# A change to a kernel

A Trainium2 kernel in raw Bass. Each change is traced through the code before it is run; then its result is given, and at the end why.

## The inputs

From the reference program:

~~~python
kernel_name = 'mk_flamingo_gated_d2_seqx_r8_1dc51c'
~~~

The reference program's inputs, by name, type and shape:

~~~text
x: float32 [4, 256, 128]
ctx_1024: float32 [4, 256, 128]
g_xattn: float32 [2]
g_ffn: float32 [2]
L0_xattn_Wq: float32 [128, 128]
L0_xattn_Wk: float32 [128, 128]
L0_xattn_Wv: float32 [128, 128]
L0_xattn_gru_wih: float32 [384, 128]
L0_xattn_gru_whh: float32 [384, 128]
L0_xattn_gru_bih: float32 [384]
L0_xattn_gru_bhh: float32 [384]
L0_xattn_slot_norm_w: float32 [128]
L0_xattn_input_norm_w: float32 [128]
L0_ffn_gate_w: float32 [8, 128]
L0_ffn_We: float32 [8, 128, 128]
L1_xattn_Wq: float32 [128, 64]
L1_xattn_bq: float32 [64]
L1_xattn_Wk: float32 [128, 64]
L1_xattn_bk: float32 [64]
L1_xattn_Wv: float32 [128, 64]
L1_xattn_bv: float32 [64]
L1_xattn_Wo: float32 [1024, 128]
L1_xattn_bo: float32 [128]
L1_ffn_W1: float32 [8, 128, 512]
L1_ffn_b1: float32 [8, 512]
L1_ffn_W2: float32 [8, 512, 128]
L1_ffn_b2: float32 [8, 128]
L1_ffn_Wr: float32 [128, 8]
L1_ffn_br: float32 [8]
~~~

## The kernel

This version passes the check below. Parts that the changes do not touch are left out, as marked.

~~~python
import concourse.bass as bass
from concourse import mybir
from contextlib import ExitStack
def flamingo_gated_two_layer_kernel(
    nc: bass.Bass,
    x_in: bass.AP, ctx_in: bass.AP, g_xattn: bass.AP, g_ffn: bass.AP,
    a0_Wq: bass.AP, a0_Wk: bass.AP, a0_Wv: bass.AP,
    gru_wih: bass.AP, gru_whh: bass.AP, gru_bih: bass.AP, gru_bhh: bass.AP,
    slot_norm_w: bass.AP, input_norm_w: bass.AP,
    f0_gate_w: bass.AP, f0_We: bass.AP,
    a1_Wq: bass.AP, a1_bq: bass.AP, a1_Wk: bass.AP, a1_bk: bass.AP,
    a1_Wv: bass.AP, a1_bv: bass.AP, a1_Wo: bass.AP, a1_bo: bass.AP,
    f1_W1: bass.AP, f1_b1: bass.AP, f1_W2: bass.AP, f1_b2: bass.AP,
    f1_Wr: bass.AP, f1_br: bass.AP,
    out: bass.AP,
):
    f32 = mybir.dt.float32
    f32r = mybir.dt.float32r
    u32 = mybir.dt.uint32
    ALU = mybir.AluOpType
    ACT = mybir.ActivationFunctionType
    AX_X = mybir.AxisListType.X
    B, S, D = x_in.shape
    T = B * S
    P = 128
    NT = T // P
    HT = NT // 2
    HW = HT * P
    BH = B // 2
    MT = S // P
    G3 = 3
    NE = f0_We.shape[0]
    DH = a1_Wq.shape[1]
    NHEAD = a1_Wo.shape[0] // DH
    HID = f1_W1.shape[2]
    NC = HID // P
    ITERS = 3
    SCALE = float(D) ** -0.5
    QSCALE = float(DH) ** -0.5
    RMS_EPS, LN_EPS = 1e-6, 1e-5
    R_BIH, R_BHH, R_SW, R_IW = 0, 3, 6, 7
    NROW_A = 8
    R_BQ, R_BK, R_BV, R_B1 = 0, 1, 2, 3
    R_B2 = R_B1 + NE * NC
    R_GW = R_B2 + NE
    NROW = R_GW + NE
# ... lines 47 to 52 left out
    with ctx:
        def sb(name, shape, dt=f32):
            return ctx.enter_context(nc.sbuf_tensor(name, shape, dt))
        def sem(name):
            return ctx.enter_context(nc.semaphore(name))
        ident = sb("ident", [P, P])
        neg_half = sb("neg_half", [P, NT])
        ones = sb("ones", [P, 1])
        iota8 = sb("iota8", [P, NE])
        rows_a = sb("rows_a", [NROW_A, P])
        vec_a = sb("vec_a", [P, NROW_A])
# ... lines 64 to 70 left out
        bq_s = sb("bq_s", [DH, 1])
# ... lines 72 to 76 left out
        pn_tok = sb("pn_tok", [P, NT, D])
        pnT = sb("pnT", [P, T])
        kqT = sb("kqT", [P, T])
        wq0 = sb("wq0", [P, D])
        wk0 = sb("wk0", [P, D])
        wv0 = sb("wv0", [P, D])
        wih = sb("wih", [P, G3, D])
        whh = sb("whh", [P, G3, D])
        mq = sb("mq", [P, D])
        wihT = sb("wihT", [P, G3 * D])
        whhT = sb("whhT", [P, G3 * D])
        gxw = sb("gxw", [P, G3 * D])
# ... lines 89 to 109 left out
        slots = sb("slots", [P, T])
        sq = sb("sq", [P, T])
        sn = sb("sn", [P, T])
        mse = sb("mse", [P, NT])
        rst = sb("rst", [P, NT])
        neg_max = sb("neg_max", [P, NT])
        row_sum = sb("row_sum", [P, NT])
        row_inv = sb("row_inv", [P, NT])
        E = sb("E", [P, NT, S])
        pv = sb("pv", [P, NT, D + 1])
        su = sb("su", [P, NT])
        siv = sb("siv", [P, NT])
        upd_tok = sb("upd_tok", [P, NT, D])
        updT = sb("updT", [P, T])
        tr = sb("tr", [P, T])
        tz = sb("tz", [P, T])
        rg = sb("rg", [P, T])
        t1 = sb("t1", [P, T])
        t2 = sb("t2", [P, T])
        nn = sb("nn", [P, T])
        dd = sb("dd", [P, T])
# ... lines 131 to 136 left out
        pT1 = [rg, dd]
# ... lines 138 to 165 left out
        NH = 4
# ... lines 167 to 170 left out
        PS = ctx.enter_context(nc.psum_tensor("PS", [P, 8, 512], f32))
        SC = PS[:, 0:4, :].rearrange("p (h b) c -> p h b c", h=2)
        R_, Z_, XN_, HN_ = 4, 5, 6, 7
        gates_dram = nc.dram_tensor("gates_dram", [NE, T], f32, kind="Internal").ap()
        ld_wv0 = sem("ld_wv0")
        ld_x, ld_c, ld_rows, ld_gate = sem("ld_x"), sem("ld_c"), sem("ld_rows"), sem("ld_gate")
        ld_qkv0, ld_gru, ld_a1, ld_f0 = sem("ld_qkv0"), sem("ld_gru"), sem("ld_a1"), sem("ld_f0")
# ... lines 178 to 181 left out
        vecA_ps, vecA_ready = sem("vecA_ps"), sem("vecA_ready")
# ... lines 183 to 185 left out
        mq_ps, mq_ready, wT_ps, wT_ready, gxw_ps, gxw_ready = (sem(n) for n in (
            "mq_ps", "mq_ready", "wT_ps", "wT_ready", "gxw_ps", "gxw_ready"))
        css_ready, cse_ready, crs_ready, pn_ready = sem("css_ready"), sem("cse_ready"), sem("crs_ready"), sem("pn_ready")
        pnT_ps, pnT_ready, kq_ps, kq_ready = sem("pnT_ps"), sem("pnT_ready"), sem("kq_ps"), sem("kq_ready")
# ... lines 190 to 198 left out
        slots_ready, sq_ready, ms_ps, mse_ready, rst_ready, rb_ps, sn_ready = (sem(n) for n in (
            "slots_ready", "sq_ready", "ms_ps", "mse_ready", "rst_ready", "rb_ps", "sn_ready"))
        score_ps, max_ready, exp_ready, pv_ready, upd_ps, upd_tok_ready, updT_ps, updT_ready = (sem(n) for n in (
            "score_ps", "max_ready", "exp_ready", "pv_ready", "upd_ps", "upd_tok_ready", "updT_ps", "updT_ready"))
        gr_ps, gn_ps, gz_ps, tr_ready, tz_ready, cand_in, cand_ready = (sem(n) for n in (
            "gr_ps", "gn_ps", "gz_ps", "tr_ready", "tz_ready", "cand_in", "cand_ready"))
        dve_step, dve_loop, res_ready = sem("dve_step"), sem("dve_loop"), sem("res_ready")
# ... lines 206 to 215 left out
        def cols(h):
            return slice(h * HW, (h + 1) * HW)
        def tiles(h):
            return slice(h * HT, (h + 1) * HT)
        def tiled(ap, n=HT):
            return ap.rearrange("p (t d) -> p t d", t=n)
        def row(v):
            return v.rearrange("(a d) -> a d", a=1)
# ... lines 224 to 281 left out
        def _(pool):
# ... lines 283 to 285 left out
            pool.memset(neg_half[:, :], -0.5).then_inc(consts, 1)
# ... lines 287 to 298 left out
            def slot_rstd(n, h):
                pool.wait_ge(mse_ready, n)
                pool.tensor_tensor(rst[:, tiles(h)], mse[:, tiles(h)], neg_half[:, 0:HT],
                                   ALU.pow).then_inc(rst_ready, 1)
# ... lines 303 to 307 left out
            pool.tensor_tensor(we0l[:, :, :], we0[:, :, :], we0h[:, :, :].bitcast(f32), ALU.subtract).then_inc(we0_ready, 1)
            pool.tensor_tensor(wrl[:, :], wr1[:, :], wrh[:, :].bitcast(f32), ALU.subtract).then_inc(we0_ready, 1)
            def slot_trip(it):
                slot_rstd(2 * it + 2, 1)
                slot_rstd(2 * it + 3, 0)
            slot_trip(0)
# ... lines 314 to 322 left out
            def token_rstd(k):
                for h in range(2):
                    pool.wait_ge(ln_var[k], h + 1)
                    pool.tensor_tensor(rs[:, k, tiles(h)], ve[:, k, tiles(h)], neg_half[:, 0:HT],
                                       ALU.pow).then_inc(ln_rstd[k], 1)
# ... lines 328 to 359 left out
        def _(act):
# ... lines 361 to 376 left out
            for h, bank in ((0, HN_), (1, R_)):
                act.wait_ge(kq_ps, h + 1)
                act.activation(kqT[:, cols(h)], PS[:, bank, :], ACT.Copy,
                               scale=vec_a[:, R_SW:R_SW + 1]).then_inc(kq_ready, 1)
            for n, (bank, dst) in enumerate(((XN_, whhT), (Z_, wihT))):
                act.wait_ge(wT_ps, n + 1)
                act.activation(dst[:, :], PS[:, bank, 0:G3 * D], ACT.Copy).then_inc(wT_ready, 1)
            def square_slots(n, h):
                act.wait_ge(slots_ready, n)
                act.activation(sq[:, cols(h)], slots[:, cols(h)], ACT.Square).then_inc(sq_ready, 1)
            def slot_exp(n, h):
                act.wait_ge(max_ready, n)
                for j in range(HT):
                    t = h * HT + j
                    last = act.activation(E[:, t, :], SC[:, h, j // MT, (j % MT) * S:(j % MT + 1) * S],
                                          ACT.Exp, bias=neg_max[:, t:t + 1], accum_out=row_sum[:, t:t + 1])
                last.then_inc(exp_ready, 1)
            def copy_updates(n, h):
                act.wait_ge(updT_ps, n)
                act.activation(updT[:, cols(h)], PS[:, XN_, :], ACT.Copy).then_inc(updT_ready, 1)
            def gates(n, h):
                act.wait_ge(gr_ps, n)
                act.activation(tr[:, cols(h)], PS[:, R_, :], ACT.Tanh, scale=0.5,
                               bias=b_gate[:, 0:1]).then_inc(tr_ready, 1)
                act.wait_ge(gz_ps, n)
                act.activation(tz[:, cols(h)], PS[:, Z_, :], ACT.Tanh, scale=0.5,
                               bias=b_gate[:, 1:2]).then_inc(tz_ready, 1)
                act.wait_ge(cand_in, n)
                act.activation(nn[:, cols(h)], t2[:, cols(h)], ACT.Tanh,
                               bias=vec_a[:, R_BIH + 2:R_BIH + 3]).then_inc(cand_ready, 1)
            act.wait_ge(bias_ready, 1)
            def slot_trip(it):
                square_slots(2 * it + 2, 1)
                slot_exp(2 * it + 1, 0)
                copy_updates(2 * it + 1, 0)
                slot_exp(2 * it + 2, 1)
                gates(2 * it + 1, 0)
                copy_updates(2 * it + 2, 1)
                square_slots(2 * it + 3, 0)
                gates(2 * it + 2, 1)
            slot_trip(0)
# ... lines 418 to 428 left out
            def norm_high(k, h):
                act.wait_ge(ln_back[k], h + 1)
                act.activation(xh[:, cols(h)], PS[:, 2 * h + 1, :], ACT.Copy).then_inc(xh_ready, 1)
            def keys1(h):
                act.wait_ge(kT1_ps, h + 1)
                act.activation(kT1[:, cols(h)], PS[0:DH, 6 + h, :], ACT.Identity,
                               bias=vec[0:DH, R_BK:R_BK + 1]).then_inc(kT1_ready, 1)
            def values1(n, h):
                act.wait_ge(vo1_ps, n)
                act.activation(vo1[:, tiles(h), :], tiled(PS[:, 4 + h, :]), ACT.Copy,
                               scale=tg[:, 1:2]).then_inc(vo1_ready, 1)
# ... lines 440 to 490 left out
        def _(dve):
            steps = [0]
            def link(ins):
                steps[0] += 1
                ins.then_inc(dve_step, 1)
                dve.wait_ge(dve_step, steps[0])
            def ln_stats(k, h):
                for j in range(HT):
                    last = dve.bn_stats(st[:, k, h * HT + j, :], x_tok[:, h * HT + j, :])
                link(last)
                for j in range(HT):
                    last = dve.bn_aggr(mv[:, k, h * HT + j, :], st[:, k, h * HT + j, :])
                link(last)
                dve.tensor_scalar_add(ve[:, k, tiles(h)], mv[:, k, tiles(h), 1], LN_EPS).then_inc(ln_var[k], 1)
            def ln_normalise(k, h):
                dve.wait_ge(ln_rstd[k], h + 1)
                for j in range(HT):
                    t = h * HT + j
                    last = dve.tensor_scalar(xn_tok[:, t, :], x_tok[:, t, :], mv[:, k, t, 0:1], rs[:, k, t:t + 1],
                                             ALU.subtract, ALU.mult)
                last.then_inc(ln_norm[k], 1)
            def norm_low(k, h, n):
                dve.wait_ge(xh_ready, n)
                dve.tensor_tensor(xl[:, cols(h)], PS[:, 2 * h + 1, :], xh[:, cols(h)].bitcast(f32),
                                  ALU.subtract).then_inc(xl_ready, 1)
# ... lines 516 to 534 left out
            dve.tensor_scalar_mul(b_gate[:, :], b_sum[:, :], 0.5).then_inc(bias_ready, 1)
            def slot_ms(n, h):
                dve.wait_ge(ms_ps, n)
                dve.tensor_scalar(mse[:, tiles(h)], SC[:, h, 0, 0:HT], 1.0 / D, RMS_EPS,
                                  ALU.mult, ALU.add).then_inc(mse_ready, 1)
            def slot_norm(n, h):
                dve.wait_ge(rb_ps, n)
                dve.tensor_tensor(sn[:, cols(h)], SC[:, h, 1, :], slots[:, cols(h)], ALU.mult).then_inc(sn_ready, 1)
            slot_ms(1, 0)
            slot_norm(1, 0)
            dve.wait_ge(gxw_ps, 1)
            dve.tensor_scalar(gxw[:, :], PS[:, R_, 0:G3 * D], vec_a[:, R_IW:R_IW + 1], None,
                              ALU.mult).then_inc(gxw_ready, 1)
            LOOP_STEPS = 2 * 7
            def slot_trip(it):
                k = [0]
                def loop_link(ins):
                    k[0] += 1
                    ins.then_inc(dve_loop, 1)
                    dve.wait_ge(dve_loop, LOOP_STEPS * it + k[0])
                def slot_max(n, h):
                    dve.wait_ge(score_ps, n)
                    dve.tensor_reduce(neg_max[:, tiles(h)], SC[:, h, :, :].rearrange("p b (m k) -> p (b m) k", m=MT),
                                      AX_X, ALU.max, negate=True).then_inc(max_ready, 1)
                def slot_values(n, h):
                    dve.wait_ge(exp_ready, n)
                    loop_link(dve.reciprocal(row_inv[:, tiles(h)], row_sum[:, tiles(h)]))
                    inv = row_inv[:, tiles(h)].rearrange("p (t a) -> p t a", a=1)
                    dve.tensor_copy(pv[:, tiles(h), D:D + 1], inv)
                    dve.tensor_tensor(pv[:, tiles(h), 0:D], pn_tok[:, tiles(h), :],
                                      inv.to_broadcast([P, HT, D]), ALU.mult).then_inc(pv_ready, 1)
                def scale_updates(n, h):
                    dve.wait_ge(upd_ps, n)
                    u = SC[:, h, :, 0:MT * (D + 1)].rearrange("p b (t c) -> p b t c", c=D + 1)
                    s_u = su[:, tiles(h)].rearrange("p (b t a) -> p b t a", b=BH, a=1)
                    loop_link(dve.tensor_scalar_add(s_u, u[:, :, :, D:D + 1], RMS_EPS))
                    loop_link(dve.reciprocal(siv[:, tiles(h)], su[:, tiles(h)]))
                    dve.tensor_tensor(upd_tok[:, tiles(h), :].rearrange("p (b t) d -> p b t d", b=BH),
                                      u[:, :, :, 0:D],
                                      siv[:, tiles(h)].rearrange("p (b t a) -> p b t a", b=BH, a=1)
                                      .to_broadcast([P, BH, MT, D]), ALU.mult).then_inc(upd_tok_ready, 1)
                def candidate(n, h):
                    c = cols(h)
                    dve.wait_ge(tr_ready, n)
                    loop_link(dve.tensor_scalar(rg[:, c], tr[:, c], 0.5, 0.5, ALU.mult, ALU.add))
                    dve.wait_ge(gn_ps, n)
                    loop_link(dve.scalar_tensor_tensor(t1[:, c], PS[:, HN_, :], vec_a[:, R_BHH + 2:R_BHH + 3],
                                                       rg[:, c], ALU.add, ALU.mult))
                    dve.tensor_tensor(t2[:, c], PS[:, XN_, :], t1[:, c], ALU.add).then_inc(cand_in, 1)
                def new_slots(n, h):
                    c = cols(h)
                    dve.wait_ge(cand_ready, n)
                    loop_link(dve.tensor_tensor(dd[:, c], slots[:, c], nn[:, c], ALU.subtract))
                    loop_link(dve.scalar_tensor_tensor(t1[:, c], tz[:, c], 1.0, dd[:, c], ALU.add, ALU.mult))
                    dve.scalar_tensor_tensor(slots[:, c], t1[:, c], 0.5, nn[:, c],
                                             ALU.mult, ALU.add).then_inc(slots_ready, 1)
                slot_max(2 * it + 1, 0)
                slot_values(2 * it + 1, 0)
                slot_ms(2 * it + 2, 1)
                scale_updates(2 * it + 1, 0)
                slot_norm(2 * it + 2, 1)
                slot_max(2 * it + 2, 1)
                slot_values(2 * it + 2, 1)
                candidate(2 * it + 1, 0)
                new_slots(2 * it + 1, 0)
                scale_updates(2 * it + 2, 1)
                slot_ms(2 * it + 3, 0)
                slot_norm(2 * it + 3, 0)
                candidate(2 * it + 2, 1)
                new_slots(2 * it + 2, 1)
                assert k[0] == LOOP_STEPS
            slot_trip(0)
# ... lines 607 to 628 left out
            def per_tile(ap, h):
                return ap[:, tiles(h)].rearrange("p (t a) -> p t a", a=1).to_broadcast([P, HT, NE])
# ... lines 631 to 714 left out
            def gate_output(n, s, h, first=False):
                y = PS[:, 4 + 2 * s + h, :]
                dst = acc if first else ygated
                dve.scalar_tensor_tensor(dst[:, cols(h)], y, b2s[s][:, 0:1], wbc[s][:, cols(h)],
                                         ALU.add, ALU.mult).then_inc(y1_gated, 1)
                if not first:
                    dve.wait_ge(y1_gated, 2 * n - 1 + h)
                    dve.tensor_tensor(acc[:, cols(h)], acc[:, cols(h)], ygated[:, cols(h)],
                                      ALU.add).then_inc(y1_added, 1)
# ... lines 724 to 747 left out
        def _(pe):
            def transposes(bank, src, h):
                for j in range(HT):
                    last = pe.transpose(bank[:, j * P:(j + 1) * P], src(h * HT + j), ident[:, :])
                return last
# ... lines 753 to 755 left out
            pe.wait_ge(ld_rows_a, 16 * len(row_loads_a))
            pe.transpose(PS[:, HN_, 0:NROW_A], rows_a[:, :], ident[0:NROW_A, 0:NROW_A]).then_inc(vecA_ps, 1)
            for h in range(2):
                pe.wait_ge(ln_norm[0], h + 1)
                transposes(PS[:, 2 * h, :], lambda t: xn_tok[:, t, :], h).then_inc(ln_back[0], 1)
            for h in range(2):
                pe.wait_ge(pn_ready, h + 1)
                transposes(PS[:, 2 * h + 1, :], lambda t: pn_tok[:, t, :], h).then_inc(pnT_ps, 1)
            def slot_ms(n, h):
                pe.wait_ge(sq_ready, n)
                for j in range(HT):
                    t = h * HT + j
                    last = pe.matmul(SC[:, h, 0, j:j + 1], sq[:, t * P:(t + 1) * P], ones[:, :], start=True, stop=True)
                last.then_inc(ms_ps, 1)
            def slot_rstd_rows(n, h):
                pe.wait_ge(rst_ready, n)
                for j in range(HT):
                    t = h * HT + j
                    last = pe.transpose(SC[:, h, 1, j * P:(j + 1) * P], rst[:, t:t + 1].to_broadcast([P, P]), ident[:, :])
                last.then_inc(rb_ps, 1)
            slot_ms(1, 0)
            pe.wait_ge(ld_gru, 32)
            for n, (bank, w) in enumerate(((XN_, whh), (Z_, wih))):
                for g in range(G3):
                    last = pe.transpose(PS[:, bank, g * D:(g + 1) * D], w[:, g, :], ident[:, :])
                last.then_inc(wT_ps, 1)
            pe.wait_ge(pnT_ready, 1)
            slot_rstd_rows(1, 0)
            pe.wait_ge(mq_ready, 1)
            pe.wait_ge(vecA_ready, 1)
            for h, bank in ((0, HN_), (1, R_)):
                pe.wait_ge(pnT_ready, h + 1)
                pe.matmul(PS[:, bank, :], mq[:, :], pnT[:, cols(h)], start=True, stop=True).then_inc(kq_ps, 1)
            pe.wait_ge(kq_ready, 2)
            pe.wait_ge(wT_ready, 2)
            pe.wait_ge(ld_wv0, 16)
            pe.matmul(PS[:, R_, 0:G3 * D], wv0[:, :], wihT[:, :], start=True, stop=True).then_inc(gxw_ps, 1)
            def slot_scores(n, h):
                pe.wait_ge(sn_ready, n)
                for j in range(HT):
                    t = h * HT + j
                    b = t // MT
                    last = pe.matmul(SC[:, h, j // MT, (j % MT) * S:(j % MT + 1) * S], kqT[:, t * P:(t + 1) * P],
                                     sn[:, b * S:(b + 1) * S], start=True, stop=True)
                last.then_inc(score_ps, 1)
            def slot_updates(n, h):
                pe.wait_ge(pv_ready, n)
                for b in range(BH):
                    for kt in range(MT):
                        for m in range(MT):
                            t = h * HT + b * MT + m
                            last = pe.matmul(SC[:, h, b, kt * (D + 1):(kt + 1) * (D + 1)],
                                             E[:, t, kt * P:(kt + 1) * P], pv[:, t, :],
                                             start=(m == 0), stop=(m == MT - 1))
                last.then_inc(upd_ps, 1)
            def updates_to_columns(n, h):
                pe.wait_ge(upd_tok_ready, n)
                pe.wait_ge(cand_in, n - 1)
                transposes(PS[:, XN_, :], lambda t: upd_tok[:, t, :], h).then_inc(updT_ps, 1)
            def state_gates(n, h, gates):
                c = cols(h)
                if R_ in gates:
                    pe.wait_ge(slots_ready, n)
                    pe.wait_ge(tr_ready, n - 1)
                    pe.matmul(PS[:, R_, :], whhT[:, 0:D], slots[:, c], start=True, stop=False)
                if Z_ in gates:
                    pe.wait_ge(tz_ready, n - 1)
                    pe.matmul(PS[:, Z_, :], whhT[:, D:2 * D], slots[:, c], start=True, stop=False)
                if HN_ in gates:
                    pe.wait_ge(cand_in, n - 1)
                    pe.matmul(PS[:, HN_, :], whhT[:, 2 * D:3 * D], slots[:, c], start=True, stop=True)
            def update_reset(n, h):
                pe.wait_ge(updT_ready, n)
                pe.matmul(PS[:, R_, :], gxw[:, 0:D], updT[:, cols(h)], start=False, stop=True).then_inc(gr_ps, 1)
            def update_rest(n, h):
                c = cols(h)
                pe.matmul(PS[:, XN_, :], gxw[:, 2 * D:3 * D], updT[:, c], start=True, stop=True).then_inc(gn_ps, 1)
                pe.matmul(PS[:, Z_, :], gxw[:, D:2 * D], updT[:, c], start=False, stop=True).then_inc(gz_ps, 1)
            def slot_trip(it):
                slot_scores(2 * it + 1, 0)
                if isinstance(it, int):
                    pe.wait_ge(gxw_ready, 1)
                state_gates(2 * it + 1, 0, (R_, Z_, HN_))
                slot_ms(2 * it + 2, 1)
                slot_updates(2 * it + 1, 0)
                slot_rstd_rows(2 * it + 2, 1)
                updates_to_columns(2 * it + 1, 0)
                slot_scores(2 * it + 2, 1)
                update_reset(2 * it + 1, 0)
                update_rest(2 * it + 1, 0)
                slot_updates(2 * it + 2, 1)
                state_gates(2 * it + 2, 1, (R_, Z_))
                updates_to_columns(2 * it + 2, 1)
                state_gates(2 * it + 2, 1, (HN_,))
                slot_ms(2 * it + 3, 0)
                update_reset(2 * it + 2, 1)
                slot_rstd_rows(2 * it + 3, 0)
                update_rest(2 * it + 2, 1)
            slot_trip(0)
# ... lines 855 to 872 left out
            def tokens_to_columns(k, h):
                pe.wait_ge(ln_norm[k], h + 1)
                transposes(PS[:, 2 * h + 1, :], lambda t: xn_tok[:, t, :], h).then_inc(ln_back[k], 1)
            def exact_product(bank, x_parts, w_parts):
                (xhi, xlo), (whi, wlo) = x_parts, w_parts
                pe.matmul(bank, xhi, whi, start=True, stop=False)
                pe.matmul(bank, xhi, wlo, start=False, stop=False)
                return pe.matmul(bank, xlo, whi, start=False, stop=True)
# ... lines 881 to 943 left out
            def router_logits():
                pe.wait_ge(xl_ready, 4)
                for t in range(NT):
                    c = slice(t * P, (t + 1) * P)
                    last = exact_product(PS[:, 4, t * NE:(t + 1) * NE], (xh[:, c], xl[:, c]), (wrh[:, :], wrl[:, :]))
                last.then_inc(lg1_ps, 1)
            def gate_columns():
                pe.wait_ge(gw1_ready, 1)
                for t in range(NT):
                    last = pe.transpose(PS[0:NE, 6 + t // HT, (t % HT) * P:(t % HT + 1) * P], gw1[:, t, :], ident[:, :])
                last.then_inc(gT1_ps, 1)
            def up(i, u):
                s, c = (u // NC) % 2, u % NC
                k = slice(c * P, (c + 1) * P)
                if c == 0:
                    pe.wait_ge(w1_ready, 2 * i + u // NC + 1)
                if not (isinstance(i, int) and 2 * NC * i + u < 2):
                    pe.wait_ge(hl_ready, 2 * NC * i + u - 1)
                for w, x, start, stop in ((w1h, xh, True, False), (w1h, xl, False, False), (w1l, xh, False, True)):
                    for h in range(2):
                        last = pe.matmul(PS[:, 2 * (u % 2) + h, :], w[s][:, k], x[:, cols(h)], start=start, stop=stop)
                last.then_inc(w1_ps, 1)
# ... lines 966 to 980 left out
            LAG = 2
            def expert_pair(i, last_pair):
                for u in range(2 * NC):
                    if u + LAG < 2 * NC or not last_pair:
                        up(i, u + LAG)
                    down(i, u)
# ... lines 987 to 999 left out
_INS = ["x", "ctx_1024", "g_xattn", "g_ffn", "L0_xattn_Wq", "L0_xattn_Wk", "L0_xattn_Wv",
# ... lines 1001 to 1005 left out
def kernel(**inputs):
# ... lines 1007 to 1012 left out
    for name in _INS:
        a = _np.ascontiguousarray(inputs[name])
        arrays[f"in_{name}"] = a
        args.append(nc.dram_tensor(f"in_{name}", a.shape, _mybir.dt.from_np(a.dtype), kind="ExternalInput").ap())
    shape = arrays["in_x"].shape
    args.append(nc.dram_tensor("out_x", shape, _mybir.dt.float32, kind="ExternalOutput").ap())
# ... lines 1019 to 1022 left out
~~~

## The check

Each version is built for the chip and then run in the instruction-level simulator with its race detector on. The run must end, and the outputs must be finite and agree with the reference within bounds. A version can fail by a data race, a semaphore race, a deadlock, NaN or inf, wrong values, a read of memory that it has not written, or a refusal by the build. The simulator fills memory that was never written with NaN and refuses most reads of bytes that still belong to an earlier tile. The race detector takes semaphore waits and drains, with what follows from them, as order. Queue order serves between TensorE's matmuls and transposes, except in the row-tile case below; on another engine it does not order a compute instruction's write after an earlier compute instruction's read, whatever the distance. It also counts as data races, when nothing orders them, two engines on one PSUM bank and 32-partition quadrant, reads included; two matmuls from different row tiles of one tiling mode into one bank and quadrant; and two Pool instructions in which different Q7 cores both read or both write the same 16 partitions, the cores being counted from each operand's start partition. A wait on an engine's compute instruction covers its earlier compute instructions. Most reads of SBUF or PSUM bytes last written under another tensor's name are refused, padding included.

## Change 1, to the kernel above

~~~diff
--- before.py
+++ after.py
@@ -58,6 +58,7 @@
         ident = sb("ident", [P, P])
         neg_half = sb("neg_half", [P, NT])
         ones = sb("ones", [P, 1])
+        inv_d = sb("inv_d", [P, 1])
         iota8 = sb("iota8", [P, NE])
         rows_a = sb("rows_a", [NROW_A, P])
         vec_a = sb("vec_a", [P, NROW_A])
@@ -68,6 +69,7 @@
         br_bc = sb("br_bc", [P, NE])
         b_gate = sb("b_gate", [P, 2])
         b_sum = sb("b_sum", [P, 2])
+        b_hn = sb("b_hn", [P, 1])
         bq_s = sb("bq_s", [DH, 1])
         bo_bc = sb("bo_bc", [P, D])
         bias_row = sb("bias_row", [P, D])
@@ -123,18 +125,19 @@
         updT = sb("updT", [P, T])
         tr = sb("tr", [P, T])
         tz = sb("tz", [P, T])
-        rg = sb("rg", [P, T])
+        hn = sb("hn", [P, T])
+        zg = sb("zg", [P, T])
+        zs = sb("zs", [P, T])
         t1 = sb("t1", [P, T])
         t2 = sb("t2", [P, T])
         nn = sb("nn", [P, T])
-        dd = sb("dd", [P, T])
         xn_tok = sb("xn_tok", [P, NT, D])
         xnT = sn
         ctxT = pnT
         kT1 = nn[0:DH, :]
         qT1 = sq[0:DH, :]
         vo1 = updT[:, :].rearrange("p (t d) -> p t d", t=NT)
-        pT1 = [rg, dd]
+        pT1 = [hn, zg]
         acc = t1
         odd_acc = sb("odd_acc", [P, NT, D])
         lg = sb("lg", [P, NT, NE])
@@ -202,7 +205,9 @@
             "score_ps", "max_ready", "exp_ready", "pv_ready", "upd_ps", "upd_tok_ready", "updT_ps", "updT_ready"))
         gr_ps, gn_ps, gz_ps, tr_ready, tz_ready, cand_in, cand_ready = (sem(n) for n in (
             "gr_ps", "gn_ps", "gz_ps", "tr_ready", "tz_ready", "cand_in", "cand_ready"))
-        dve_step, dve_loop, res_ready = sem("dve_step"), sem("dve_loop"), sem("res_ready")
+        ghn_ps, cand_state = sem("ghn_ps"), sem("cand_state")
+        hn_ready, zg_ready, zs_ready = sem("hn_ready"), sem("zg_ready"), sem("zs_ready")
+        dve_step, dve_loop = sem("dve_step"), sem("dve_loop")
         lg0_ps, dl_ready, ed_ready, gw0_ready, y0_ps, y0_read, y0_sum = (sem(n) for n in (
             "lg0_ps", "dl_ready", "ed_ready", "gw0_ready", "y0_ps", "y0_read", "y0_sum"))
         q1_ps, q1_ready, s1_ps, max1_ready, exp1_ready, p1_ready, pT1_ps, pT1_ready, o1_ps = (sem(n) for n in (
@@ -283,6 +288,7 @@
             pool.memset(rows[:, :], 0.0).then_inc(rows_clear, 1)
             pool.memset(ident[:, :], 0.0).then_inc(id_clear, 1)
             pool.memset(ones[:, :], 1.0)
+            pool.memset(inv_d[:, :], 1.0 / D)
             pool.memset(neg_half[:, :], -0.5).then_inc(consts, 1)
             pool.wait_ge(id_clear, 1)
             pool.affine_select(out=ident[:, :], in_=ident[:, :], compare_op=ALU.not_equal, fill=1.0,
@@ -307,10 +313,16 @@
             pool.wait_ge(we0_high, 2)
             pool.tensor_tensor(we0l[:, :, :], we0[:, :, :], we0h[:, :, :].bitcast(f32), ALU.subtract).then_inc(we0_ready, 1)
             pool.tensor_tensor(wrl[:, :], wr1[:, :], wrh[:, :].bitcast(f32), ALU.subtract).then_inc(we0_ready, 1)
-            def slot_trip(it):
+            def keep_slots(n, h):
+                pool.wait_ge(zg_ready, n)
+                pool.tensor_tensor(zs[:, cols(h)], zg[:, cols(h)], slots[:, cols(h)], ALU.mult).then_inc(zs_ready, 1)
+            def slot_trip(it, first=False):
+                if not first:
+                    slot_rstd(2 * it + 1, 0)
                 slot_rstd(2 * it + 2, 1)
-                slot_rstd(2 * it + 3, 0)
-            slot_trip(0)
+                keep_slots(2 * it + 1, 0)
+                keep_slots(2 * it + 2, 1)
+            slot_trip(0, True)
             pool.wait_ge(ld_a1, 64)
             n, k = NHEAD, 0
             while n > 1:
@@ -378,43 +390,69 @@
                 act.wait_ge(kq_ps, h + 1)
                 act.activation(kqT[:, cols(h)], PS[:, bank, :], ACT.Copy,
                                scale=vec_a[:, R_SW:R_SW + 1]).then_inc(kq_ready, 1)
-            for n, (bank, dst) in enumerate(((XN_, whhT), (Z_, wihT))):
+            for n, (bank, dst) in enumerate(((Z_, wihT), (XN_, whhT))):
                 act.wait_ge(wT_ps, n + 1)
                 act.activation(dst[:, :], PS[:, bank, 0:G3 * D], ACT.Copy).then_inc(wT_ready, 1)
             def square_slots(n, h):
                 act.wait_ge(slots_ready, n)
                 act.activation(sq[:, cols(h)], slots[:, cols(h)], ACT.Square).then_inc(sq_ready, 1)
-            def slot_exp(n, h):
-                act.wait_ge(max_ready, n)
-                for j in range(HT):
-                    t = h * HT + j
-                    last = act.activation(E[:, t, :], SC[:, h, j // MT, (j % MT) * S:(j % MT + 1) * S],
+            def slot_exp(n, h, b):
+                act.wait_ge(max_ready, 2 * n - 1 + b)
+                for m in range(MT):
+                    t = h * HT + b * MT + m
+                    last = act.activation(E[:, t, :], SC[:, h, b, m * S:(m + 1) * S],
                                           ACT.Exp, bias=neg_max[:, t:t + 1], accum_out=row_sum[:, t:t + 1])
                 last.then_inc(exp_ready, 1)
-            def copy_updates(n, h):
-                act.wait_ge(updT_ps, n)
-                act.activation(updT[:, cols(h)], PS[:, XN_, :], ACT.Copy).then_inc(updT_ready, 1)
-            def gates(n, h):
+            def state_candidate(n, h):
+                act.wait_ge(ghn_ps, n)
+                act.activation(hn[:, cols(h)], PS[:, HN_, :], ACT.Identity, scale=0.5,
+                               bias=b_hn[:, 0:1]).then_inc(hn_ready, 1)
+            def copy_updates(n, h, b):
+                c = slice(h * HW + b * S, h * HW + (b + 1) * S)
+                act.wait_ge(updT_ps, 2 * n - 1 + b)
+                act.activation(updT[:, c], SC[:, h, b, 0:S], ACT.Copy).then_inc(updT_ready, 1)
+            def reset_gate(n, h):
                 act.wait_ge(gr_ps, n)
                 act.activation(tr[:, cols(h)], PS[:, R_, :], ACT.Tanh, scale=0.5,
                                bias=b_gate[:, 0:1]).then_inc(tr_ready, 1)
+            def update_gate(n, h):
                 act.wait_ge(gz_ps, n)
                 act.activation(tz[:, cols(h)], PS[:, Z_, :], ACT.Tanh, scale=0.5,
                                bias=b_gate[:, 1:2]).then_inc(tz_ready, 1)
+                act.wait_ge(tz_ready, n)
+                act.activation(zg[:, cols(h)], tz[:, cols(h)], ACT.Copy, scale=0.5, bias=0.5).then_inc(zg_ready, 1)
+            def candidate_tanh(n, h):
                 act.wait_ge(cand_in, n)
                 act.activation(nn[:, cols(h)], t2[:, cols(h)], ACT.Tanh,
                                bias=vec_a[:, R_BIH + 2:R_BIH + 3]).then_inc(cand_ready, 1)
             act.wait_ge(bias_ready, 1)
-            def slot_trip(it):
-                square_slots(2 * it + 2, 1)
-                slot_exp(2 * it + 1, 0)
-                copy_updates(2 * it + 1, 0)
-                slot_exp(2 * it + 2, 1)
-                gates(2 * it + 1, 0)
-                copy_updates(2 * it + 2, 1)
-                square_slots(2 * it + 3, 0)
-                gates(2 * it + 2, 1)
-            slot_trip(0)
+            def slot_trip(it, first=False):
+                a, b = 2 * it + 1, 2 * it + 2
+                if not first:
+                    square_slots(a, 0)
+                    state_candidate(a, 0)
+                square_slots(b, 1)
+                slot_exp(a, 0, 0)
+                slot_exp(a, 0, 1)
+                if first:
+                    act.wait_ge(gxw_ps, 1)
+                    act.activation(gxw[:, :], PS[:, XN_, 0:G3 * D], ACT.Copy,
+                                   scale=vec_a[:, R_IW:R_IW + 1]).then_inc(gxw_ready, 1)
+                    state_candidate(a, 0)
+                state_candidate(b, 1)
+                copy_updates(a, 0, 0)
+                slot_exp(b, 1, 0)
+                copy_updates(a, 0, 1)
+                slot_exp(b, 1, 1)
+                reset_gate(a, 0)
+                update_gate(a, 0)
+                copy_updates(b, 1, 0)
+                candidate_tanh(a, 0)
+                copy_updates(b, 1, 1)
+                reset_gate(b, 1)
+                update_gate(b, 1)
+                candidate_tanh(b, 1)
+            slot_trip(0, True)
             with act.Fori(1, ITERS) as it:
                 slot_trip(it)
             act.wait_ge(ld_gate, 32)
@@ -532,78 +570,89 @@
                                   crs[:, tiles(h)].rearrange("p (t a) -> p t a", a=1).to_broadcast([P, HT, D]),
                                   ALU.mult).then_inc(pn_ready, 1)
             link(dve.tensor_tensor(b_sum[:, :], vec_a[:, R_BIH:R_BIH + 2], vec_a[:, R_BHH:R_BHH + 2], ALU.add))
+            dve.tensor_scalar_mul(b_hn[:, :], vec_a[:, R_BHH + 2:R_BHH + 3], 0.5)
             dve.tensor_scalar_mul(b_gate[:, :], b_sum[:, :], 0.5).then_inc(bias_ready, 1)
             def slot_ms(n, h):
                 dve.wait_ge(ms_ps, n)
-                dve.tensor_scalar(mse[:, tiles(h)], SC[:, h, 0, 0:HT], 1.0 / D, RMS_EPS,
-                                  ALU.mult, ALU.add).then_inc(mse_ready, 1)
+                dve.tensor_scalar_add(mse[:, tiles(h)], SC[:, h, 0, 0:HT], RMS_EPS).then_inc(mse_ready, 1)
             def slot_norm(n, h):
                 dve.wait_ge(rb_ps, n)
                 dve.tensor_tensor(sn[:, cols(h)], SC[:, h, 1, :], slots[:, cols(h)], ALU.mult).then_inc(sn_ready, 1)
             slot_ms(1, 0)
             slot_norm(1, 0)
-            dve.wait_ge(gxw_ps, 1)
-            dve.tensor_scalar(gxw[:, :], PS[:, R_, 0:G3 * D], vec_a[:, R_IW:R_IW + 1], None,
-                              ALU.mult).then_inc(gxw_ready, 1)
             LOOP_STEPS = 2 * 7
-            def slot_trip(it):
+            def slot_trip(it, first=False):
                 k = [0]
                 def loop_link(ins):
                     k[0] += 1
                     ins.then_inc(dve_loop, 1)
                     dve.wait_ge(dve_loop, LOOP_STEPS * it + k[0])
-                def slot_max(n, h):
-                    dve.wait_ge(score_ps, n)
-                    dve.tensor_reduce(neg_max[:, tiles(h)], SC[:, h, :, :].rearrange("p b (m k) -> p (b m) k", m=MT),
+                def batch(h, b):
+                    return slice(h * HT + b * MT, h * HT + (b + 1) * MT)
+                def slot_max(n, h, b):
+                    dve.wait_ge(score_ps, 2 * n - 1 + b)
+                    dve.tensor_reduce(neg_max[:, batch(h, b)], SC[:, h, b, :].rearrange("p (m k) -> p m k", m=MT),
                                       AX_X, ALU.max, negate=True).then_inc(max_ready, 1)
-                def slot_values(n, h):
-                    dve.wait_ge(exp_ready, n)
-                    loop_link(dve.reciprocal(row_inv[:, tiles(h)], row_sum[:, tiles(h)]))
-                    inv = row_inv[:, tiles(h)].rearrange("p (t a) -> p t a", a=1)
-                    dve.tensor_copy(pv[:, tiles(h), D:D + 1], inv)
-                    dve.tensor_tensor(pv[:, tiles(h), 0:D], pn_tok[:, tiles(h), :],
-                                      inv.to_broadcast([P, HT, D]), ALU.mult).then_inc(pv_ready, 1)
-                def scale_updates(n, h):
-                    dve.wait_ge(upd_ps, n)
-                    u = SC[:, h, :, 0:MT * (D + 1)].rearrange("p b (t c) -> p b t c", c=D + 1)
-                    s_u = su[:, tiles(h)].rearrange("p (b t a) -> p b t a", b=BH, a=1)
-                    loop_link(dve.tensor_scalar_add(s_u, u[:, :, :, D:D + 1], RMS_EPS))
-                    loop_link(dve.reciprocal(siv[:, tiles(h)], su[:, tiles(h)]))
-                    dve.tensor_tensor(upd_tok[:, tiles(h), :].rearrange("p (b t) d -> p b t d", b=BH),
-                                      u[:, :, :, 0:D],
-                                      siv[:, tiles(h)].rearrange("p (b t a) -> p b t a", b=BH, a=1)
-                                      .to_broadcast([P, BH, MT, D]), ALU.mult).then_inc(upd_tok_ready, 1)
+                def slot_values(n, h, b):
+                    t = batch(h, b)
+                    dve.wait_ge(exp_ready, 2 * n - 1 + b)
+                    loop_link(dve.reciprocal(row_inv[:, t], row_sum[:, t]))
+                    inv = row_inv[:, t].rearrange("p (t a) -> p t a", a=1)
+                    dve.tensor_copy(pv[:, t, D:D + 1], inv)
+                    dve.tensor_tensor(pv[:, t, 0:D], pn_tok[:, t, :], inv.to_broadcast([P, MT, D]),
+                                      ALU.mult).then_inc(pv_ready, 1)
+                def scale_updates(n, h, b):
+                    t = batch(h, b)
+                    dve.wait_ge(upd_ps, 2 * n - 1 + b)
+                    u = SC[:, h, b, 0:MT * (D + 1)].rearrange("p (t c) -> p t c", c=D + 1)
+                    loop_link(dve.tensor_scalar_add(su[:, t].rearrange("p (t a) -> p t a", a=1), u[:, :, D:D + 1], RMS_EPS))
+                    loop_link(dve.reciprocal(siv[:, t], su[:, t]))
+                    dve.tensor_tensor(upd_tok[:, t, :], u[:, :, 0:D],
+                                      siv[:, t].rearrange("p (t a) -> p t a", a=1).to_broadcast([P, MT, D]),
+                                      ALU.mult).then_inc(upd_tok_ready, 1)
+                def candidate_state(n, h):
+                    c = cols(h)
+                    dve.wait_ge(tr_ready, n)
+                    dve.wait_ge(hn_ready, n)
+                    ins = dve.scalar_tensor_tensor(t1[:, c], tr[:, c], 1.0, hn[:, c], ALU.add, ALU.mult)
+                    ins.then_inc(cand_state, 1)
                 def candidate(n, h):
                     c = cols(h)
-                    dve.wait_ge(tr_ready, n)
-                    loop_link(dve.tensor_scalar(rg[:, c], tr[:, c], 0.5, 0.5, ALU.mult, ALU.add))
                     dve.wait_ge(gn_ps, n)
-                    loop_link(dve.scalar_tensor_tensor(t1[:, c], PS[:, HN_, :], vec_a[:, R_BHH + 2:R_BHH + 3],
-                                                       rg[:, c], ALU.add, ALU.mult))
+                    dve.wait_ge(cand_state, n)
                     dve.tensor_tensor(t2[:, c], PS[:, XN_, :], t1[:, c], ALU.add).then_inc(cand_in, 1)
                 def new_slots(n, h):
                     c = cols(h)
                     dve.wait_ge(cand_ready, n)
-                    loop_link(dve.tensor_tensor(dd[:, c], slots[:, c], nn[:, c], ALU.subtract))
-                    loop_link(dve.scalar_tensor_tensor(t1[:, c], tz[:, c], 1.0, dd[:, c], ALU.add, ALU.mult))
-                    dve.scalar_tensor_tensor(slots[:, c], t1[:, c], 0.5, nn[:, c],
-                                             ALU.mult, ALU.add).then_inc(slots_ready, 1)
-                slot_max(2 * it + 1, 0)
-                slot_values(2 * it + 1, 0)
-                slot_ms(2 * it + 2, 1)
-                scale_updates(2 * it + 1, 0)
-                slot_norm(2 * it + 2, 1)
-                slot_max(2 * it + 2, 1)
-                slot_values(2 * it + 2, 1)
-                candidate(2 * it + 1, 0)
-                new_slots(2 * it + 1, 0)
-                scale_updates(2 * it + 2, 1)
-                slot_ms(2 * it + 3, 0)
-                slot_norm(2 * it + 3, 0)
-                candidate(2 * it + 2, 1)
-                new_slots(2 * it + 2, 1)
+                    dve.wait_ge(zs_ready, n)
+                    loop_link(dve.scalar_tensor_tensor(t1[:, c], zg[:, c], 1.0, nn[:, c], ALU.subtract, ALU.mult))
+                    dve.tensor_tensor(slots[:, c], zs[:, c], t1[:, c], ALU.subtract).then_inc(slots_ready, 1)
+                a, b = 2 * it + 1, 2 * it + 2
+                if not first:
+                    slot_ms(a, 0)
+                    slot_norm(a, 0)
+                slot_max(a, 0, 0)
+                slot_max(a, 0, 1)
+                slot_values(a, 0, 0)
+                slot_ms(b, 1)
+                slot_values(a, 0, 1)
+                slot_norm(b, 1)
+                scale_updates(a, 0, 0)
+                scale_updates(a, 0, 1)
+                slot_max(b, 1, 0)
+                slot_max(b, 1, 1)
+                slot_values(b, 1, 0)
+                slot_values(b, 1, 1)
+                candidate_state(a, 0)
+                scale_updates(b, 1, 0)
+                scale_updates(b, 1, 1)
+                candidate(a, 0)
+                new_slots(a, 0)
+                candidate_state(b, 1)
+                candidate(b, 1)
+                new_slots(b, 1)
                 assert k[0] == LOOP_STEPS
-            slot_trip(0)
+            slot_trip(0, True)
             with dve.Fori(1, ITERS) as it:
                 slot_trip(it)
             dve.wait_ge(tg_ready, 1)
@@ -755,17 +804,25 @@
             pe.matmul(PS[:, R_, 0:D], wk0[:, :], wq0[:, :], start=True, stop=True).then_inc(mq_ps, 1)
             pe.wait_ge(ld_rows_a, 16 * len(row_loads_a))
             pe.transpose(PS[:, HN_, 0:NROW_A], rows_a[:, :], ident[0:NROW_A, 0:NROW_A]).then_inc(vecA_ps, 1)
-            for h in range(2):
+            def slots_to_columns(h):
                 pe.wait_ge(ln_norm[0], h + 1)
                 transposes(PS[:, 2 * h, :], lambda t: xn_tok[:, t, :], h).then_inc(ln_back[0], 1)
-            for h in range(2):
+            def context_to_columns(h):
                 pe.wait_ge(pn_ready, h + 1)
                 transposes(PS[:, 2 * h + 1, :], lambda t: pn_tok[:, t, :], h).then_inc(pnT_ps, 1)
+            def slot_keys(h, bank):
+                pe.wait_ge(mq_ready, 1)
+                pe.wait_ge(pnT_ready, h + 1)
+                pe.matmul(PS[:, bank, :], mq[:, :], pnT[:, cols(h)], start=True, stop=True).then_inc(kq_ps, 1)
+            def gru_transposes(bank, w):
+                for g in range(G3):
+                    last = pe.transpose(PS[:, bank, g * D:(g + 1) * D], w[:, g, :], ident[:, :])
+                last.then_inc(wT_ps, 1)
             def slot_ms(n, h):
                 pe.wait_ge(sq_ready, n)
                 for j in range(HT):
                     t = h * HT + j
-                    last = pe.matmul(SC[:, h, 0, j:j + 1], sq[:, t * P:(t + 1) * P], ones[:, :], start=True, stop=True)
+                    last = pe.matmul(SC[:, h, 0, j:j + 1], sq[:, t * P:(t + 1) * P], inv_d[:, :], start=True, stop=True)
                 last.then_inc(ms_ps, 1)
             def slot_rstd_rows(n, h):
                 pe.wait_ge(rst_ready, n)
@@ -773,85 +830,108 @@
                     t = h * HT + j
                     last = pe.transpose(SC[:, h, 1, j * P:(j + 1) * P], rst[:, t:t + 1].to_broadcast([P, P]), ident[:, :])
                 last.then_inc(rb_ps, 1)
+            pe.wait_ge(vecA_ready, 1)
+            slots_to_columns(0)
+            slots_to_columns(1)
+            context_to_columns(0)
             slot_ms(1, 0)
-            pe.wait_ge(ld_gru, 32)
-            for n, (bank, w) in enumerate(((XN_, whh), (Z_, wih))):
-                for g in range(G3):
-                    last = pe.transpose(PS[:, bank, g * D:(g + 1) * D], w[:, g, :], ident[:, :])
-                last.then_inc(wT_ps, 1)
+            slot_keys(0, HN_)
+            context_to_columns(1)
             pe.wait_ge(pnT_ready, 1)
             slot_rstd_rows(1, 0)
-            pe.wait_ge(mq_ready, 1)
-            pe.wait_ge(vecA_ready, 1)
-            for h, bank in ((0, HN_), (1, R_)):
-                pe.wait_ge(pnT_ready, h + 1)
-                pe.matmul(PS[:, bank, :], mq[:, :], pnT[:, cols(h)], start=True, stop=True).then_inc(kq_ps, 1)
-            pe.wait_ge(kq_ready, 2)
-            pe.wait_ge(wT_ready, 2)
-            pe.wait_ge(ld_wv0, 16)
-            pe.matmul(PS[:, R_, 0:G3 * D], wv0[:, :], wihT[:, :], start=True, stop=True).then_inc(gxw_ps, 1)
-            def slot_scores(n, h):
+            slot_keys(1, R_)
+            pe.wait_ge(ld_gru, 32)
+            gru_transposes(Z_, wih)
+            gru_transposes(XN_, whh)
+            def slot_scores(n, h, b):
                 pe.wait_ge(sn_ready, n)
-                for j in range(HT):
-                    t = h * HT + j
-                    b = t // MT
-                    last = pe.matmul(SC[:, h, j // MT, (j % MT) * S:(j % MT + 1) * S], kqT[:, t * P:(t + 1) * P],
-                                     sn[:, b * S:(b + 1) * S], start=True, stop=True)
+                for m in range(MT):
+                    t = h * HT + b * MT + m
+                    last = pe.matmul(SC[:, h, b, m * S:(m + 1) * S], kqT[:, t * P:(t + 1) * P],
+                                     sn[:, h * HW + b * S:h * HW + (b + 1) * S], start=True, stop=True)
                 last.then_inc(score_ps, 1)
-            def slot_updates(n, h):
-                pe.wait_ge(pv_ready, n)
-                for b in range(BH):
-                    for kt in range(MT):
-                        for m in range(MT):
-                            t = h * HT + b * MT + m
-                            last = pe.matmul(SC[:, h, b, kt * (D + 1):(kt + 1) * (D + 1)],
-                                             E[:, t, kt * P:(kt + 1) * P], pv[:, t, :],
-                                             start=(m == 0), stop=(m == MT - 1))
+            def slot_updates(n, h, b):
+                pe.wait_ge(pv_ready, 2 * n - 1 + b)
+                for kt in range(MT):
+                    for m in range(MT):
+                        t = h * HT + b * MT + m
+                        last = pe.matmul(SC[:, h, b, kt * (D + 1):(kt + 1) * (D + 1)],
+                                         E[:, t, kt * P:(kt + 1) * P], pv[:, t, :],
+                                         start=(m == 0), stop=(m == MT - 1))
                 last.then_inc(upd_ps, 1)
-            def updates_to_columns(n, h):
-                pe.wait_ge(upd_tok_ready, n)
-                pe.wait_ge(cand_in, n - 1)
-                transposes(PS[:, XN_, :], lambda t: upd_tok[:, t, :], h).then_inc(updT_ps, 1)
-            def state_gates(n, h, gates):
-                c = cols(h)
-                if R_ in gates:
-                    pe.wait_ge(slots_ready, n)
+            def updates_to_columns(n, h, b):
+                pe.wait_ge(upd_tok_ready, 2 * n - 1 + b)
+                for m in range(MT):
+                    last = pe.transpose(SC[:, h, b, m * P:(m + 1) * P], upd_tok[:, h * HT + b * MT + m, :], ident[:, :])
+                last.then_inc(updT_ps, 1)
+            def state_reset(n, h):
+                pe.wait_ge(slots_ready, n)
+                if not (isinstance(n, int) and n == 1):
                     pe.wait_ge(tr_ready, n - 1)
-                    pe.matmul(PS[:, R_, :], whhT[:, 0:D], slots[:, c], start=True, stop=False)
-                if Z_ in gates:
+                pe.matmul(PS[:, R_, :], whhT[:, 0:D], slots[:, cols(h)], start=True, stop=False)
+            def state_update(n, h):
+                pe.wait_ge(slots_ready, n)
+                if not (isinstance(n, int) and n == 1):
                     pe.wait_ge(tz_ready, n - 1)
-                    pe.matmul(PS[:, Z_, :], whhT[:, D:2 * D], slots[:, c], start=True, stop=False)
-                if HN_ in gates:
+                pe.matmul(PS[:, Z_, :], whhT[:, D:2 * D], slots[:, cols(h)], start=True, stop=False)
+            def state_candidate(n, h):
+                pe.wait_ge(slots_ready, n)
+                if not (isinstance(n, int) and n == 1):
+                    pe.wait_ge(hn_ready, n - 1)
+                pe.matmul(PS[:, HN_, :], whhT[:, 2 * D:3 * D], slots[:, cols(h)], start=True, stop=True).then_inc(ghn_ps, 1)
+            def update_reset(n, h):
+                pe.wait_ge(updT_ready, 2 * n)
+                pe.matmul(PS[:, R_, :], gxw[:, 0:D], updT[:, cols(h)], start=False, stop=True).then_inc(gr_ps, 1)
+            def update_update(n, h):
+                pe.matmul(PS[:, Z_, :], gxw[:, D:2 * D], updT[:, cols(h)], start=False, stop=True).then_inc(gz_ps, 1)
+            def update_candidate(n, h):
+                if not (isinstance(n, int) and n == 1):
                     pe.wait_ge(cand_in, n - 1)
-                    pe.matmul(PS[:, HN_, :], whhT[:, 2 * D:3 * D], slots[:, c], start=True, stop=True)
-            def update_reset(n, h):
-                pe.wait_ge(updT_ready, n)
-                pe.matmul(PS[:, R_, :], gxw[:, 0:D], updT[:, cols(h)], start=False, stop=True).then_inc(gr_ps, 1)
-            def update_rest(n, h):
-                c = cols(h)
-                pe.matmul(PS[:, XN_, :], gxw[:, 2 * D:3 * D], updT[:, c], start=True, stop=True).then_inc(gn_ps, 1)
-                pe.matmul(PS[:, Z_, :], gxw[:, D:2 * D], updT[:, c], start=False, stop=True).then_inc(gz_ps, 1)
-            def slot_trip(it):
-                slot_scores(2 * it + 1, 0)
-                if isinstance(it, int):
+                pe.matmul(PS[:, XN_, :], gxw[:, 2 * D:3 * D], updT[:, cols(h)], start=True, stop=True).then_inc(gn_ps, 1)
+            def slot_trip(it, first=False):
+                a, b = 2 * it + 1, 2 * it + 2
+                if not first:
+                    slot_ms(a, 0)
+                    state_candidate(a, 0)
+                    state_update(a, 0)
+                    slot_rstd_rows(a, 0)
+                    state_reset(a, 0)
+                else:
+                    pe.wait_ge(kq_ready, 1)
+                slot_scores(a, 0, 0)
+                slot_scores(a, 0, 1)
+                slot_ms(b, 1)
+                if first:
+                    pe.wait_ge(kq_ready, 2)
+                    pe.wait_ge(wT_ready, 2)
+                    pe.wait_ge(ld_wv0, 16)
+                    pe.matmul(PS[:, XN_, 0:G3 * D], wv0[:, :], wihT[:, :], start=True, stop=True).then_inc(gxw_ps, 1)
+                    state_candidate(a, 0)
+                    state_update(a, 0)
+                    state_reset(a, 0)
+                slot_rstd_rows(b, 1)
+                state_candidate(b, 1)
+                slot_updates(a, 0, 0)
+                slot_updates(a, 0, 1)
+                slot_scores(b, 1, 0)
+                updates_to_columns(a, 0, 0)
+                slot_scores(b, 1, 1)
+                updates_to_columns(a, 0, 1)
+                if first:
                     pe.wait_ge(gxw_ready, 1)
-                state_gates(2 * it + 1, 0, (R_, Z_, HN_))
-                slot_ms(2 * it + 2, 1)
-                slot_updates(2 * it + 1, 0)
-                slot_rstd_rows(2 * it + 2, 1)
-                updates_to_columns(2 * it + 1, 0)
-                slot_scores(2 * it + 2, 1)
-                update_reset(2 * it + 1, 0)
-                update_rest(2 * it + 1, 0)
-                slot_updates(2 * it + 2, 1)
-                state_gates(2 * it + 2, 1, (R_, Z_))
-                updates_to_columns(2 * it + 2, 1)
-                state_gates(2 * it + 2, 1, (HN_,))
-                slot_ms(2 * it + 3, 0)
-                update_reset(2 * it + 2, 1)
-                slot_rstd_rows(2 * it + 3, 0)
-                update_rest(2 * it + 2, 1)
-            slot_trip(0)
+                update_reset(a, 0)
+                slot_updates(b, 1, 0)
+                update_update(a, 0)
+                slot_updates(b, 1, 1)
+                update_candidate(a, 0)
+                updates_to_columns(b, 1, 0)
+                state_reset(b, 1)
+                updates_to_columns(b, 1, 1)
+                state_update(b, 1)
+                update_reset(b, 1)
+                update_update(b, 1)
+                update_candidate(b, 1)
+            slot_trip(0, True)
             with pe.Fori(1, ITERS) as it:
                 slot_trip(it)
             for h in range(2):
~~~

### Trace

1. Diff in order.
- SBUF: `inv_d`, `b_hn`, `hn`, `zg`, `zs` added; `rg`, `dd` removed; `pT1 = [hn, zg]`.
- Semaphores: `ghn_ps`, `cand_state`, `hn_ready`, `zg_ready`, `zs_ready` added; `res_ready` removed.
- Pool: `inv_d` memset; `keep_slots` writes `zs`; `slot_rstd` for half 0 moves to the next trip's head.
- ACT: `wT` order swapped; exp and update copies split per batch; `state_candidate` (bank 7); `zg`; `gxw` copy from bank 6.
- DVE: `b_hn`; `mse` add only; max, values and scaling per batch; `candidate_state`; shorter `new_slots`.
- PE: prologue reordered; `inv_d` in `slot_ms`; scores and updates per batch; update transposes go to `SC` instead of `XN_`; state matmuls split.

2. Shapes. A 512-column half with `HW = HT*P` gives HT=4, NT=8; the batch indexing uses BH=2, MT=2, S=256, D=128. `SC[:, h, b, :]` is bank 2h+b. Old scores used `sn[:, b*S...]` with b=t//MT; new uses `h*HW + b*S`. For h=1, b=1: 512+256=768, and old t=6 gave 3*256=768. Equal.

3. New constants. Is `inv_d` written before PE reads it? Its memset precedes the `consts` increment and the `ident` work on Pool, and a wait on a later Pool instruction covers it; PE cannot transpose properly without `ident`. PE's own wait is in unprinted lines. `b_hn` precedes `b_gate`, whose `bias_ready` ACT awaits before the trips. 1/128 is exact, so `slot_ms` gives the mean and only eps remains.

4. Prologue banks. `slot_keys(0, HN_)` overwrites bank 7 where vecA lay: `vecA_ready` is awaited first. `slot_keys(1, R_)` overwrites the mq bank after `mq_ready`. `gru_transposes` increments `wT_ps` for Z_, then XN_, and ACT reads in that order. The `gxw` matmul into XN_ follows `wT_ready, 2`; state matmuls into HN_ and R_ follow `kq_ready, 2`. Can the reorder hang? PE now awaits `vecA_ready` before the slot transposes, and `sq_ready, 1` before the second context transpose. The first square and the vecA and pnT evacuations are in left-out lines (361-376 and others), so their order cannot be checked; nothing printed forms a cycle.

5. Per-batch counts. Half n, batch b waits for 2n-1+b: n=1 gives 1,2; n=2 gives 3,4; n=5 gives 9,10; last n=6 gives 11,12. Each of `score_ps`, `max_ready`, `exp_ready`, `pv_ready`, `upd_ps`, `upd_tok_ready`, `updT_ps`, `updT_ready` gets one increment per batch, issued in that order. `update_reset` waits `2*n`, which means both batches. One engine increments each.

6. `LOOP_STEPS`: values 4×1, scaling 4×2, `new_slots` 2×1, total 14 = 2*7. The assertion holds.

7. Trip 0 for deadlock. PE: scores(1) batches 0,1; `slot_ms(2)`; gxw; state matmuls; `slot_rstd_rows(2)` needs `rst_ready` 2, from DVE `slot_ms(b,1)`, which follows values(1,batch 0) needing `exp_ready` 1. ACT squares half 1, then does both exps before waiting `gxw_ps`. No loop. PE `state_candidate(2)` needs `hn_ready` 1, which ACT gives after the gxw copy. Then updates (pv 1,2), scores(2), transposes (upd_tok 1,2): DVE does both scalings before `slot_max(b)`. ACT copy, exp, copy, exp match. `update_reset(1)` needs `updT_ready` 2, given before exp(2, batch 1). DVE `candidate_state(1)` needs `tr_ready` 1, and ACT `reset_gate` needs `gr_ps` 1, already issued. PE transposes(2, batch 1) follow `state_reset(2)`, needing `tr_ready` 1. ACT's last copy follows `candidate_tanh(1)`, needing `cand_in` 1; DVE reaches `candidate(1)` after scaling(2), which needs `upd_ps` 4, issued before PE's transposes. Progress everywhere.

8. Trip 1, n=3: ACT `square_slots(3,0)` waits `slots_ready` 3, reached by `new_slots(1,0)` on top of two initial increments. PE `slot_ms(3)` follows; Pool's head `slot_rstd(3,0)` comes after `keep_slots(2,1)`, whose `zg_ready` 2 needs only `gz_ps` 2. Trip 2 repeats with n=5,6. The old trailing n=7 norm is gone along with its Pool, ACT, DVE and PE parts, so no printed wait is left without its increment.

9. Bank collisions. Bank 0 over a half: PE `slot_ms`, DVE read, PE scores (after `sn_ready`, later than the DVE read), DVE max, ACT exp (after `max_ready`), PE updates (after `pv_ready`, downstream of exp), DVE scaling, PE transposes (after `upd_tok_ready`), ACT copy. The next `slot_ms` follows PE's `updT_ready, 2n`. Bank 1 has the same chain with `slot_rstd_rows`; banks 2,3 likewise. R_ is guarded by `tr_ready, n-1`, Z_ by `tz_ready, n-1`, HN_ by `hn_ready, n-1`, XN_ by `cand_in, n-1`; gxw's read of XN_ is guarded by `gxw_ready`. In `slot_updates` each start/stop pair finishes before the next start clears the bank's bits, so the zero-region rule of the Trainium skill's page "PSUM — Partial Sum Buffer" is respected. R_ and Z_ groups stay open, but alone in their banks.

10. SBUF hazards. Can `new_slots` overwrite `slots` while Pool reads it? `dve.wait_ge(zs_ready, n)` stops that. Pool's read sees fresh slots through `zg_ready`, `gz_ps` and PE's `slots_ready` wait. PE reads of slots for R_, Z_, HN_ finish before `tr_ready`, `zs_ready`, `hn_ready`, all awaited by DVE. `t1`: `candidate_state` write, `cand_state` wait, candidate read, then `cand_ready` before `new_slots` rewrites it, then `loop_link`. Across trips, ACT rewrites `hn`, `tz`, `zg` only after a `slots_ready` wait or a product of it, and that increment follows DVE's uses and Pool's. The `tz` to `zg` step has its own `tz_ready` wait. `updT`, `upd_tok`, `E`, `pv` go through the same chain.

11. Arithmetic. `hn` = 0.5(gh+b), `t1` = (tanh+1)hn = r(gh+b). `zg` = 0.5·tanh+0.5 = z. `t1` = (z-1)n and slots = z·h - t1 = z·h + (1-z)n. Correct. Does `ACT.Copy` with `bias=0.5` apply the bias? The page "ScalarE: Activation LUTs" of the Trainium skill gives `func(scale * in + bias)` with immediates allowed; special Copy operand handling is mentioned without detail on the skill's page "ScalarE activation tables: per-element evaluation and per-set limits", which leaves a small doubt.

12. Legality and later aliases. Pool touches only SBUF, starting at partition 0. SBUF growth is about 4 KiB per partition; the total cannot be formed. `pT1` reuses `hn`, `zg` after their last readers feed `slots_ready`. No printed line uses `res_ready`.

13. Weighing: no printed fault. The riskiest new access is Pool's read of `slots` against DVE's rewrite, closed by `dve.wait_ge(zs_ready, n)`. Remaining risk is the prologue order against unprinted ACT lines, and Copy's bias. The forecast is a pass.

Verdict before the run: it passes the check (chance of passing: 77 in 100).

### Result

The version passed the check.

## Why change 1 passed

A near version failed with a data race:

~~~text
RaceCondition: Single-core race (core 0)
READ(kqT) without proper synchronization with prior op WRITE(kqT) which is Activation instruction #14, but this READ is only synchronized with Activation instructions through #13.
Prior Instruction I-338 : ACT Activation wait:S[kq_ps]>=1 out=[dt.float32@kqT_set:[[1024, 128], [1, 512]]] in=[dt.float32@PS_set+3584:[[4096, 128], [1, 512]], 0, dt.float32@vec_a_set+6:[[8, 128], [1, 1]], 0] func=ActivationFunctionType.Copy  update:S[kq_ready]++1
[cut]
~~~

From that version to this one:

~~~diff
--- before.py
+++ after.py
@@ -897,4 +897,6 @@
                     slot_rstd_rows(a, 0)
                     state_reset(a, 0)
+                else:
+                    pe.wait_ge(kq_ready, 1)
                 slot_scores(a, 0, 0)
                 slot_scores(a, 0, 1)
~~~

The place where it could most easily have broken is the first trip's scores. `slot_scores(a, 0, 0)` reads `kqT[:, t * P:(t + 1) * P]`, which ACT writes from `PS[:, bank, :]` with `.then_inc(kq_ready, 1)`. Before the change, PE waited `kq_ready, 2` in its prologue, ahead of all scores. The change moves that wait below `slot_scores` and `slot_ms(b, 1)`, next to the `gxw` matmul, so half 0 needs its own wait: `else: pe.wait_ge(kq_ready, 1)`.

The near version lacks those two lines. Its message names a read of `kqT` synchronized with Activation only through #13, while the write is Activation #14, whose output covers 512 columns from the start of `kqT` and whose wait is `kq_ps>=1`: the half 0 key copy. The scores' remaining wait, `sn_ready`, goes back through `ms_ps` and `sq_ready`, and PE waits earlier on `mq_ready`, `vecA_ready` and `pnT_ready`; none of these is a wait on the key copy. By the message they reach no further than Activation #13, whose line is not printed.

Value 1 is enough for half 0, since the one ACT loop increments h=0 first; half 1's scores come after `kq_ready, 2`. The rule, a cross-engine read needs a wait that covers the write, comes from the message and the check; the skill's architecture page also makes engines synchronize only through semaphores.

The trace in hindsight. The forecast was right, but the trace never tested the deciding place. Step 4 cites `kq_ready, 2` only for banks HN_ and R_; no step asks what orders the reads of `kqT`, and `kq_ready, 1` is not mentioned. Step 13 misjudges in naming as "The riskiest new access" Pool's read of `slots`: the near run broke at the first read of `kqT`, an old access that the change orders anew, closed by `pe.wait_ge(kq_ready, 1)`. The counts recounted in steps 5 and 6 hold: 11 and 12 for n=6, and 4 + 8 + 2 = 14. Steps 3 and 4 rested partly on left-out lines, step 11 on a guess about Copy's bias; the pass settles these for the simulator, not the chip.

To carry over. When a prologue wait moves below a consumer on the same engine, list every buffer that the old wait covered, not just the banks, and find the wait that now precedes each read.
